# Query projection: full unrolling of the token turns, double-buffered transposed activations, next-turn normalisation pulled forward, weight low parts moved to GpSimd

A Trainium2 kernel in raw Bass, reviewed for correctness before it was run.

## The reference

~~~python
import numpy as np
import jax
import jax.numpy as jnp
def _softmax(x, axis=-1):
    return jax.nn.softmax(x, axis=axis)
def _gelu(x):
    return jax.nn.gelu(x, approximate=True)
def _silu(x):
    return jax.nn.silu(x)
def _sigmoid(x):
    return jax.nn.sigmoid(x)
def _layernorm(x, axis=-1, eps=1e-05):
    m = jnp.mean(x, axis=axis, keepdims=True)
    v = jnp.var(x, axis=axis, keepdims=True)
    return (x - m) / jnp.sqrt(v + eps)
def _scatter_add(tgt, idx, src, axis=0):
    return tgt.at[idx].add(src)
def _segment_sum(src, seg, n):
    return jax.ops.segment_sum(src, seg, n)
kernel_name = 'mk_perceiver_d1_seqx_r2_850773'
def setup_inputs(seed: int=0):
    np.random.seed(seed)
    _w = jnp.asarray
    def _rec_inputs():
        import jax
        import jax.numpy as jnp
        _rk = jax.random.key(seed)
        x = -0.0002928 + 1 * jax.random.normal(jax.random.fold_in(_rk, 1), (64, 32, 512), jnp.float32)
        _lenS = 32 - jax.random.randint(jax.random.fold_in(_rk, 7), (64,), 0, max(1, 32 // 4) + 1, jnp.int32)
        _lenS2 = 257 - jax.random.randint(jax.random.fold_in(_rk, 8), (64,), 0, max(1, 257 // 4) + 1, jnp.int32)
        _ctx_1024P = jax.random.normal(jax.random.fold_in(_rk, 11), (64, 16, 512), jnp.float32)
        _ctx_1024c = jax.random.dirichlet(jax.random.fold_in(_rk, 511), 0.3 * jnp.ones((16,), jnp.float32), (64, 257))
        _ctx_1024t = jnp.einsum('bsk,bkd->bsd', _ctx_1024c, _ctx_1024P)
        _ctx_1024t = _ctx_1024t * jax.lax.rsqrt(jnp.mean(jnp.square(_ctx_1024t)) + 1e-12) * 0.953939
        ctx_1024 = 4.13588e-05 + 0.999923 * (_ctx_1024t + 0.3 * jax.random.normal(jax.random.fold_in(_rk, 611), (64, 257, 512), jnp.float32))
        return (x, ctx_1024)
    x, ctx_1024 = _rec_inputs()
    def _L0_xattn_setup():
        import jax, jax.numpy as jnp
        import numpy as np
        DIM = 512
        NUM_HEADS = 16
        DIM_HEAD = 64
        INNER = NUM_HEADS * DIM_HEAD
        SCALE = DIM_HEAD ** (-0.5)
        def _layernorm(x, gamma, beta, eps=1e-05):
            mu = jnp.mean(x, axis=-1, keepdims=True)
            var = jnp.mean(jnp.square(x - mu), axis=-1, keepdims=True)
            return (x - mu) * jax.lax.rsqrt(var + eps) * gamma + beta
        key = jax.random.key(seed)
        ks = jax.random.split(key, 8)
        B, SQ, SK = (2, 1024, 2048)
        x = jax.random.normal(ks[0], (B, SQ, DIM), dtype=jnp.float32)
        context = jax.random.normal(ks[1], (B, SK, DIM), dtype=jnp.float32)
        ln_gamma = jnp.ones((DIM,), jnp.float32)
        ln_beta = jnp.zeros((DIM,), jnp.float32)
        w_q = jax.random.normal(ks[2], (DIM, INNER), dtype=jnp.float32) / np.sqrt(DIM)
        w_kv = jax.random.normal(ks[3], (DIM, 2 * INNER), dtype=jnp.float32) / np.sqrt(DIM)
        w_out = jax.random.normal(ks[4], (INNER, DIM), dtype=jnp.float32) / np.sqrt(INNER)
        b_out = jnp.zeros((DIM,), jnp.float32)
        gate = jnp.array([0.5], jnp.float32)
        return {'x': x, 'context': context, 'ln_gamma': ln_gamma, 'ln_beta': ln_beta, 'w_q': w_q, 'w_kv': w_kv, 'w_out': w_out, 'b_out': b_out, 'gate': gate}
    _L0_xattn_all = _L0_xattn_setup()
    _L0_xattn_in = {k: v for k, v in _L0_xattn_all.items() if k in ('ln_gamma', 'ln_beta', 'w_q', 'w_kv', 'w_out', 'b_out', 'gate')}
    del _L0_xattn_all
    def _L0_attn_setup():
        import jax, jax.numpy as jnp
        import numpy as np
        DIMS = 512
        HEADS = 16
        HEAD_DIM = DIMS // HEADS
        key = jax.random.key(seed)
        k_x, k_q, k_k, k_v = jax.random.split(key, 4)
        scale = 1.0 / np.sqrt(DIMS)
        return {'input_seq_embs': jax.random.normal(k_x, (4, 2048, DIMS), dtype=jnp.float32), 'W_Q': jax.random.normal(k_q, (DIMS, DIMS), dtype=jnp.float32) * scale, 'W_K': jax.random.normal(k_k, (DIMS, DIMS), dtype=jnp.float32) * scale, 'W_V': jax.random.normal(k_v, (DIMS, DIMS), dtype=jnp.float32) * scale}
    _L0_attn_all = _L0_attn_setup()
    _L0_attn_in = {k: v for k, v in _L0_attn_all.items() if k in ('W_Q', 'W_K', 'W_V')}
    del _L0_attn_all
    def _L0_ffn_setup():
        import jax, jax.numpy as jnp
        import numpy as np
        DIM = 512
        HIDDEN = 1536
        SCALE = 1.0 / 127.0
        def _dequant(w_int, dtype):
            return w_int.astype(dtype) * jnp.asarray(SCALE, dtype)
        key = jax.random.key(seed)
        k_x, k_g, k_u, k_d = jax.random.split(key, 4)
        x = jax.random.normal(k_x, (4, 1024, DIM), dtype=jnp.float32)
        w_gate = jax.random.randint(k_g, (HIDDEN, DIM), -127, 128, dtype=jnp.int32)
        w_up = jax.random.randint(k_u, (HIDDEN, DIM), -127, 128, dtype=jnp.int32)
        w_down = jax.random.randint(k_d, (DIM, HIDDEN), -127, 128, dtype=jnp.int32)
        return {'x': x, 'w_gate': w_gate, 'w_up': w_up, 'w_down': w_down}
    _L0_ffn_all = _L0_ffn_setup()
    _L0_ffn_in = {k: v for k, v in _L0_ffn_all.items() if k in ('w_gate', 'w_up', 'w_down')}
    del _L0_ffn_all
    return {'x': x, 'ctx_1024': ctx_1024, 'L0_xattn_ln_gamma': _L0_xattn_in['ln_gamma'], 'L0_xattn_ln_beta': _L0_xattn_in['ln_beta'], 'L0_xattn_w_q': _L0_xattn_in['w_q'], 'L0_xattn_w_kv': _L0_xattn_in['w_kv'], 'L0_xattn_w_out': _L0_xattn_in['w_out'], 'L0_xattn_b_out': _L0_xattn_in['b_out'], 'L0_xattn_gate': _L0_xattn_in['gate'], 'L0_attn_W_Q': _L0_attn_in['W_Q'], 'L0_attn_W_K': _L0_attn_in['W_K'], 'L0_attn_W_V': _L0_attn_in['W_V'], 'L0_ffn_w_gate': _L0_ffn_in['w_gate'], 'L0_ffn_w_up': _L0_ffn_in['w_up'], 'L0_ffn_w_down': _L0_ffn_in['w_down']}
def reference(x, ctx_1024, L0_xattn_ln_gamma, L0_xattn_ln_beta, L0_xattn_w_q, L0_xattn_w_kv, L0_xattn_w_out, L0_xattn_b_out, L0_xattn_gate, L0_attn_W_Q, L0_attn_W_K, L0_attn_W_V, L0_ffn_w_gate, L0_ffn_w_up, L0_ffn_w_down):
    import jax
    import jax.numpy as jnp
    def _L0_xattn_ref(x, context, ln_gamma, ln_beta, w_q, w_kv, w_out, b_out, gate):
        import jax, jax.numpy as jnp
        import numpy as np
        DIM = 512
        NUM_HEADS = 16
        DIM_HEAD = 64
        INNER = NUM_HEADS * DIM_HEAD
        SCALE = DIM_HEAD ** (-0.5)
        def _layernorm(x, gamma, beta, eps=1e-05):
            mu = jnp.mean(x, axis=-1, keepdims=True)
            var = jnp.mean(jnp.square(x - mu), axis=-1, keepdims=True)
            return (x - mu) * jax.lax.rsqrt(var + eps) * gamma + beta
        B, SQ, _ = x.shape
        SK = context.shape[1]
        xn = _layernorm(x, ln_gamma, ln_beta)
        q = (xn @ w_q).reshape(B, SQ, NUM_HEADS, DIM_HEAD)
        kv = context @ w_kv
        k, v = jnp.split(kv, 2, axis=-1)
        k = k.reshape(B, SK, NUM_HEADS, DIM_HEAD)
        v = v.reshape(B, SK, NUM_HEADS, DIM_HEAD)
        scores = jnp.einsum('bqhd,bkhd->bhqk', q * SCALE, k)
        attn = jax.nn.softmax(scores, axis=-1)
        out = jnp.einsum('bhqk,bkhd->bqhd', attn, v).reshape(B, SQ, INNER)
        out = out @ w_out + b_out
        return out * jnp.tanh(gate[0])
    def _L0_attn_ref(input_seq_embs, W_Q, W_K, W_V):
        import jax, jax.numpy as jnp
        import numpy as np
        DIMS = 512
        HEADS = 16
        HEAD_DIM = DIMS // HEADS
        B, L, d = input_seq_embs.shape
        H, hd = (HEADS, HEAD_DIM)
        Q = (input_seq_embs @ W_Q.T).reshape(B, L, H, hd)
        K = (input_seq_embs @ W_K.T).reshape(B, L, H, hd)
        V = (input_seq_embs @ W_V.T).reshape(B, L, H, hd)
        sK = jax.nn.softmax(jnp.swapaxes(K, -1, -2), axis=-1)
        tran_V = jnp.einsum('bldh,blhe->blde', sK, V)
        out = jnp.einsum('blhd,blde->blhe', jax.nn.softmax(Q, axis=-1), tran_V)
        return out.reshape(B, L, d)
    def _L0_ffn_ref(x, w_gate, w_up, w_down):
        import jax, jax.numpy as jnp
        import numpy as np
        DIM = 512
        HIDDEN = 1536
        SCALE = 1.0 / 127.0
        def _dequant(w_int, dtype):
            return w_int.astype(dtype) * jnp.asarray(SCALE, dtype)
        wg = _dequant(w_gate, x.dtype)
        wu = _dequant(w_up, x.dtype)
        wd = _dequant(w_down, x.dtype)
        gate = jnp.einsum('bsd,hd->bsh', x, wg)
        up = jnp.einsum('bsd,hd->bsh', x, wu)
        h = jax.nn.silu(gate) * up
        return jnp.einsum('bsh,dh->bsd', h, wd)
    x = x + _L0_xattn_ref(_layernorm(x, axis=-1), ctx_1024, L0_xattn_ln_gamma, L0_xattn_ln_beta, L0_xattn_w_q, L0_xattn_w_kv, L0_xattn_w_out, L0_xattn_b_out, L0_xattn_gate)
    x = x + _L0_attn_ref(_layernorm(x, axis=-1), L0_attn_W_Q, L0_attn_W_K, L0_attn_W_V)
    x = x + _L0_ffn_ref(_layernorm(x, axis=-1), L0_ffn_w_gate, L0_ffn_w_up, L0_ffn_w_down)
    return x
_drawn_inputs = setup_inputs
def setup_inputs(seed=0):
    import zlib
    import numpy as np
    out = dict(_drawn_inputs(seed))
    spreads = {'L0_xattn_ln_gamma': (1.0, 0.55),
     'L0_xattn_ln_beta': (0.0, 0.578),
     'L0_xattn_b_out': (0.0, 0.1)}
    factors = {}
    for name, (base, spread) in spreads.items():
        noise = np.random.default_rng([zlib.crc32(name.encode()), seed]).standard_normal(out[name].shape)
        drawn = base * np.exp(spread * noise) if base else spread * noise
        out[name] = jnp.asarray(drawn.astype(out[name].dtype))
    for name, factor in factors.items():
        out[name] = (out[name] * factor).astype(out[name].dtype)
    return out
~~~

## The kernel before

This version passed the check below.

Parts that the change does not touch are left out, as marked.

~~~python
from contextlib import ExitStack
import concourse.bass as bass
from concourse import mybir
ALU = mybir.AluOpType
ACT = mybir.ActivationFunctionType
F32 = mybir.dt.float32
F32R = mybir.dt.float32r
AX_X = mybir.AxisListType.X
P = 128
EPS = 1e-5
class Count:
    def __init__(self, sem, per, credit=0):
        self.sem, self.per, self.credit = sem, per, credit
    def at(self, turn, n):
        first = turn if isinstance(turn, int) else turn.min_val
        assert first * self.per + self.credit + n > 0
        return turn * self.per + (self.credit + n)
class Chain:
    def __init__(self, eng, sem, turn, per, before=0):
        self.eng, self.sem, self.turn, self.per, self.n = eng, sem, turn, per, before
    def step(self, ins):
        self.n += 1
        ins.then_inc(self.sem, 1)
        self.eng.wait_ge(self.sem, self.turn * self.per + self.n)
class Scope:
    def __init__(self, nc, ctx, name):
        self.nc, self.ctx, self.name = nc, ctx, name
    def sb(self, name, shape, dt=F32):
        return self.ctx.enter_context(self.nc.sbuf_tensor(f"{self.name}_{name}", shape, dt))
    def pair(self, name, shape):
        return self.sb(name + "_hi", shape, F32R), self.sb(name + "_lo", shape, F32R)
    def psum(self):
        return self.ctx.enter_context(self.nc.psum_tensor(f"{self.name}_ps", [P, 8, 512], F32))
    def sem(self, name):
        return self.ctx.enter_context(self.nc.semaphore(f"{self.name}_{name}"))
# ... lines 36 to 39 left out
def three(pe, out, lhs, rhs, start, stop):
    pe.matmul(out, lhs[0], rhs[0], start=start, stop=False)
    pe.matmul(out, lhs[0], rhs[1], start=False, stop=False)
    return pe.matmul(out, lhs[1], rhs[0], start=False, stop=stop)
class WeightSplit:
    RING = 6
    def __init__(self, s, pieces, width, dt=F32, scale=1.0):
        self.pieces, self.scale = pieces, scale
        self.raw = [s.sb(f"raw{i}", [P, width], dt) for i in range(self.RING)]
        self.loaded = [s.sem(f"w_loaded{i}") for i in range(self.RING)]
        self.hi_done, self.lo_done = s.sem("w_hi_done"), s.sem("w_lo_done")
    def load(self, eng, numbers):
        for n in numbers:
            if n >= self.RING:
                eng.wait_ge(self.lo_done, n - self.RING + 1)
            eng.dma_start(self.raw[n % self.RING][:, :], self.pieces[n][0]).then_inc(self.loaded[n % self.RING], 16)
    def round(self, act, numbers):
        for n in numbers:
            act.wait_ge(self.loaded[n % self.RING], 16 * (n // self.RING + 1))
            act.activation(self.pieces[n][1], self.raw[n % self.RING][:, :], ACT.Copy, scale=self.scale)\
                .then_inc(self.hi_done, 1)
    def split(self, dve, numbers):
        for n in numbers:
            dve.wait_ge(self.loaded[n % self.RING], 16 * (n // self.RING + 1))
            dve.wait_ge(self.hi_done, n + 1)
            dve.scalar_tensor_tensor(self.pieces[n][2], self.raw[n % self.RING][:, :], self.scale,
                                     f32(self.pieces[n][1]), ALU.mult, ALU.subtract).then_inc(self.lo_done, 1)
def load_split(nc, name, pieces, width):
    with ExitStack() as ctx:
        s = Scope(nc, ctx, name)
        weights, numbers = WeightSplit(s, pieces, width), range(len(pieces))
        block = ctx.enter_context(nc.Block())
        @block.sync
        def _(sp):
            weights.load(sp, numbers)
        @block.scalar
        def _(act):
            weights.round(act, numbers)
        @block.vector
        def _(dve):
            weights.split(dve, numbers)
def norm_moments(dve, chain, src, stats, moments, shifted, tiles, asked):
    for i in range(tiles):
        ins = dve.bn_stats(stats[:, i, :], src[:, i, :])
    chain.step(ins)
    dve.memset(shifted[:, 0:tiles], EPS)
    for i in range(tiles):
        ins = dve.bn_aggr(moments[:, i, :], stats[:, i, :])
    chain.step(ins)
    dve.tensor_tensor(shifted[:, 0:tiles], shifted[:, 0:tiles], moments[:, 0:tiles, 1], ALU.add)\
        .then_inc(asked.sem, 1)
def norm_scale(dve, dst, src, moments, rstd, tiles):
    for i in range(tiles):
        ins = dve.tensor_scalar(dst[:, i, :], src[:, i, :], moments[:, i, 0:1], rstd[:, i:i + 1],
                                ALU.subtract, ALU.mult)
    return ins
def project_queries(nc, ahead, x, gamma, beta, wq, q_dram, identity, scale):
    tokens, dim = x.shape
    inner = wq.shape[1]
    DC, PAIRS, TT = dim // P, inner // P, 4
    N = TT * P
    TURNS = tokens // N
    with ExitStack() as ctx:
        s = Scope(nc, ctx, "q")
        w = s.pair("wq", [P, DC * inner])
        wsrc = wq.rearrange("(c p) n -> c p n", p=P)
        pieces = []
        for c in range(DC):
            for h in range(inner // dim):
                a = c * inner + h * dim
                pieces.append((wsrc[c, :, h * dim:(h + 1) * dim], w[0][:, a:a + dim], w[1][:, a:a + dim]))
        weights = WeightSplit(s, pieces, dim)
        wt = [t[:, :].rearrange("p (c n) -> p c n", c=DC) for t in w]
        xin, xn, xn2 = s.sb("xin", [P, TT, dim]), s.sb("xn", [P, TT, dim]), s.sb("xn2", [P, TT, dim])
        stats, moments = s.sb("stats", [P, TT, 6]), s.sb("moments", [P, TT, 2])
        shifted, rstd, power = s.sb("shifted", [P, TT]), s.sb("rstd", [P, TT]), s.sb("power", [P, TT])
        ident = s.sb("ident", [P, P])
        g, b = s.sb("gamma", [P, DC]), s.sb("beta", [P, DC])
        affine = s.sb("affine", [P, DC, N])
        xT = s.pair("xT", [P, DC, N])
        q = s.sb("q", [P, PAIRS, N])
        ps = s.psum()
        once, x_loaded, q_stored = s.sem("once"), s.count("x_loaded", 16), [s.count(f"q_stored{m}", 16, 16)
                                                                               for m in range(PAIRS // 2)]
        normed, early = s.count("normed", 1), s.sem("early")
        DVE_STEPS = 5
        dve_chain = s.sem("dve_chain")
        var_ready, rstd_done, power_set = s.count("var_ready", 2), s.count("rstd_done", 2), s.sem("power_set")
        turned, affine_done = s.count("turned", DC), s.count("affine_done", DC, 0)
        xhi_done, xlo_done = s.count("xhi_done", DC), s.count("xlo_done", DC)
        q_ready, q_done = s.count("q_ready", PAIRS), s.count("q_done", PAIRS)
        block = ctx.enter_context(nc.Block())
        @block.sync
        def _(sp):
            def load(tokens_of):
                sp.dma_start(xin[:, :, :], x[tokens_of, :].rearrange("(i p) d -> p i d", p=P))\
                    .then_inc(x_loaded.sem, 16)
            load(bass.ds(0, N))
            sp.dma_start(ident[:, :], identity).then_inc(once, 16)
            sp.dma_start(g[:, :], gamma).then_inc(once, 16)
            sp.dma_start(b[:, :], beta).then_inc(once, 16)
            weights.load(sp, range(len(pieces)))
            sp.wait_ge(normed.sem, normed.at(0, 1))
            load(bass.ds(N, N))
            sp.dma_start(ahead.wk[:, :, :], ahead.wk_src).then_inc(early, 16)
            sp.dma_start(ahead.w_v[:, :, :], ahead.wv_src).then_inc(early, 16)
            sp.dma_start(ahead.raw_T[:, :, :], ahead.T_src).then_inc(early, 16)
            sp.dma_start(ahead.raw_n[:, :, :], ahead.n_src).then_inc(early, 16)
            with sp.Fori(1, TURNS - 1) as t:
                sp.wait_ge(normed.sem, normed.at(t, 1))
                load(bass.ds(t * N + N, N))
            for done in q_stored:
                sp.wait_ge(done.sem, done.at(0, 16))
            sp.dma_start(ahead.q[:, :, :], q_dram[:, :, 0:P]).then_inc(early, 16)
            sp.wait_ge(early, 80)
        @block.gpsimd
        def _(pool):
            pool.memset(power[:, :], -0.5).then_inc(power_set, 1)
            pool.wait_ge(power_set, 1)
            with pool.Fori(0, TURNS) as t:
                for k in range(2):
                    pool.wait_ge(var_ready.sem, var_ready.at(t, k + 1))
                    pool.tensor_tensor(rstd[:, :], shifted[:, :], power[:, :], ALU.pow).then_inc(rstd_done.sem, 1)
        @block.vector
        def _(dve):
            def norm_parts(t, ahead, chain):
                def first_moments():
                    dve.wait_ge(x_loaded.sem, x_loaded.at(t, 16 * (ahead + 1)))
                    norm_moments(dve, chain, xin, stats, moments, shifted, TT, var_ready)
                def first_scale():
                    dve.wait_ge(rstd_done.sem, rstd_done.at(t, 2 * ahead + 1))
                    chain.step(norm_scale(dve, xn, xin, moments, rstd, TT))
                def second_moments():
                    norm_moments(dve, chain, xn, stats, moments, shifted, TT, var_ready)
                def second_scale():
                    dve.wait_ge(rstd_done.sem, rstd_done.at(t, 2 * ahead + 2))
                    norm_scale(dve, xn2, xn, moments, rstd, TT).then_inc(normed.sem, 1)
                def affine_part(chunks):
                    for c in chunks:
                        dve.wait_ge(turned.sem, turned.at(t, DC * ahead + c + 1))
                        dve.tensor_scalar(affine[:, c, :], ps[:, c, :], g[:, c:c + 1], b[:, c:c + 1],
                                          ALU.mult, ALU.add).then_inc(affine_done.sem, 1)
                return first_moments, first_scale, second_moments, second_scale, lambda: affine_part(range(DC))
            def turn(t, parts):
                for c in range(DC):
                    dve.wait_ge(xhi_done.sem, xhi_done.at(t, c + 1))
                    dve.tensor_tensor(xT[1][:, c, :], affine[:, c, :], f32(xT[0][:, c, :]), ALU.subtract)\
                        .then_inc(xlo_done.sem, 1)
                for part in parts:
                    part()
            dve.wait_ge(once, 48)
            parts = norm_parts(0, 0, Chain(dve, dve_chain, 0, DVE_STEPS))
            half = len(pieces) // 2
            for n, part in enumerate(parts):
                part()
                if n == 0:
                    weights.split(dve, range(half))
                if n == 2:
                    weights.split(dve, range(half, len(pieces)))
            with dve.Fori(0, TURNS - 1) as t:
                chain = Chain(dve, dve_chain, t, DVE_STEPS, DVE_STEPS)
                turn(t, norm_parts(t, 1, chain))
                assert chain.n == 2 * DVE_STEPS
            turn(TURNS - 1, ())
        @block.scalar
        def _(act):
            for done in q_stored:
                act.sem_inc(done.sem, 16)
            weights.round(act, range(len(pieces)))
            with act.Fori(0, TURNS) as t:
                def store(m):
                    act.wait_ge(q_done.sem, q_done.at(t, 2 * m + 2))
                    act.dma_start(q_dram[:, 2 * m:2 * m + 2, bass.ds(t * N, N)], q[:, 2 * m:2 * m + 2, :])\
                        .then_inc(q_stored[m].sem, 16)
                for c in range(DC):
                    act.wait_ge(affine_done.sem, affine_done.at(t, c + 1))
                    act.activation(xT[0][:, c, :], affine[:, c, :], ACT.Copy).then_inc(xhi_done.sem, 1)
                for j in range(PAIRS):
                    act.wait_ge(q_ready.sem, q_ready.at(t, j + 1))
                    if j % 2 == 0:
                        act.wait_ge(q_stored[j // 2].sem, q_stored[j // 2].at(t, 0))
                    act.activation(q[:, j, :], ps[:, 4 + j % 4, :], ACT.Copy, scale=scale).then_inc(q_done.sem, 1)
                    if j % 2 == 0 and j > 0:
                        store(j // 2 - 1)
                store(PAIRS // 2 - 1)
            for done in q_stored:
                act.wait_ge(done.sem, 16 * TURNS + 16)
        @block.tensor
        def _(pe):
            def turn_x(t, ahead):
                pe.wait_ge(normed.sem, normed.at(t, ahead + 1))
                for c in range(DC):
                    for i in range(TT):
                        mm = pe.transpose(ps[:, c, i * P:(i + 1) * P], xn2[:, i, c * P:(c + 1) * P], ident[:, :])
                    mm.then_inc(turned.sem, 1)
            def turn(t, more):
                for j in range(PAIRS):
                    if j >= 4:
                        pe.wait_ge(q_done.sem, q_done.at(t, j - 3))
                    for c in range(DC):
                        if j == 0:
                            pe.wait_ge(xlo_done.sem, xlo_done.at(t, c + 1))
                        mm = three(pe, ps[:, 4 + j % 4, :], [a[:, c, j * P:(j + 1) * P] for a in wt],
                                   [a[:, c, :] for a in xT], c == 0, c == DC - 1)
                    mm.then_inc(q_ready.sem, 1)
                    if j == PAIRS - 2 and more:
                        turn_x(t, 1)
            pe.wait_ge(once, 48)
            turn_x(0, 0)
            pe.wait_ge(weights.lo_done, len(pieces))
            with pe.Fori(0, TURNS - 1) as t:
                turn(t, True)
            turn(TURNS - 1, False)
def cross_attention(nc, ahead, ctx_nat, ctx_T, last_T, q_dram, v_dram, o_hi, o_lo, identity, heads):
    B, SK, dim = ctx_nat.shape
    inner = v_dram.shape[1]
    DC, PAIRS = dim // P, inner // P
    tokens = q_dram.shape[2]
    SQ = tokens // B
    GB = P // SQ
    TURNS = B // GB
    KT = SK // P
    SKE = SK + 1
    HT = P // SQ
    TILES = heads // HT
    HE = inner // heads
    assert SK == KT * P + 1 and TILES == 4 and DC == 4 and KT == 2 and 2 * HE == P
    with ExitStack() as ctx:
        s = Scope(nc, ctx, "x")
        wk, w_v, q, raw_n, raw_T = ahead.wk, ahead.w_v, ahead.q, ahead.raw_n, ahead.raw_T
        fold = s.pair("fold", [P, DC, GB, heads * SQ])
        mix = s.sb("mix", [P, DC, GB, heads * SQ])
        cn = [s.pair(f"cn{i}", [P, KT, dim]) for i in range(2)]
        cT = [s.pair(f"cT{i}", [P, DC, SKE]) for i in range(2)]
        prob = s.sb("prob", [P, TILES, SKE])
        pT = [s.pair(f"pT{i}", [P, KT, heads * SQ]) for i in range(2)]
        last_p = s.sb("last_p", [P, heads, GB, SQ])
        last_v = s.sb("last_v", [P, inner // 2])
        last_z = s.sb("last_z", [P, GB, TILES, GB])
        o = s.pair("o", [P, PAIRS // 2, P])
        ident = s.sb("ident", [P, P])
        negmax, total, share = s.sb("negmax", [P, TILES]), s.sb("total", [P, TILES]), s.sb("share", [P, TILES])
        ps = s.psum()
        S_BANK, T_BANK, L_BANK, M_BANK = (0, 1, 2, 5), (3, 4), 5, (6, 7)
        O_BANK = (6, 7)
        A, B2, C = (0, 1), (2, 5), (3, 4)
        FOLD_BANK = (A, B2, C, A, B2, C, C, C)
        FOLD_AFTER = {3: 2, 4: 4, 5: 6, 6: 12, 7: 14}
        once, cleared = s.sem("once"), s.sem("cleared")
        q_loaded, v_loaded = s.count("q_loaded", 16), s.count("v_loaded", 32)
        n_loaded, T_loaded = s.count("n_loaded", 16 * GB), s.count("T_loaded", 16 * GB)
        nhi_done, Thi_done = s.count("nhi_done", GB), s.count("Thi_done", GB)
        nlo_done, Tlo_done = s.count("nlo_done", GB), s.count("Tlo_done", GB)
        fold_ready = s.count("fold_ready", PAIRS)
        fold_hi, fold_lo = s.count("fold_hi", 2 * PAIRS), s.count("fold_lo", 2 * PAIRS)
        scores_ready = s.count("scores_ready", GB * TILES)
        max_done, exp_done = s.count("max_done", GB * TILES), s.count("exp_done", GB * TILES)
        share_done, probs_ready = s.count("share_done", GB * TILES), s.count("probs_ready", GB * TILES)
        last_ready = s.count("last_ready", GB)
        turned, last_turned = s.count("turned", GB * KT), s.count("last_turned", GB)
        pT_hi, pT_lo = s.count("pT_hi", GB * KT), s.count("pT_lo", GB * KT)
        last_copy = s.count("last_copy", GB)
# ... lines 302 to 308 left out
        def of_head(a, h):
            return a[:, :, :, h * SQ:(h + 1) * SQ].rearrange("p c b n -> p (c b) n")
        @block.sync
        def _(sp):
# ... lines 313 to 317 left out
            def load_q(t, ahead):
                sp.dma_start(q[:, :, :], q_dram[:, :, bass.ds((t + ahead) * P, P)]).then_inc(q_loaded.sem, 16)
            def load_v(t, m):
                sp.wait_ge(o_ready.sem, o_ready.at(t, m))
# ... lines 322 to 328 left out
            def turn(t, more):
# ... lines 330 to 347 left out
                store_out(t, 1)
            sp.dma_start(ident[:, :], identity).then_inc(once, 16)
            sp.dma_start(lT, last_T.rearrange("(c p) b -> p c b", p=P)).then_inc(l_loaded, 16)
            for done in (T_loaded, q_loaded, n_loaded):
# ... lines 352 to 366 left out
        def _(pool):
            def low_T(t, b):
                pool.wait_ge(Thi_done.sem, Thi_done.at(t, b + 1))
                pool.tensor_tensor(cT[b % 2][1][:, :, 0:SK], raw_T[:, :, :], f32(cT[b % 2][0][:, :, 0:SK]),
                                   ALU.subtract).then_inc(Tlo_done.sem, 1)
            def low_n(t, b):
                pool.wait_ge(nhi_done.sem, nhi_done.at(t, b + 1))
                pool.tensor_tensor(cn[b % 2][1][:, :, :], raw_n[:, :, :], f32(cn[b % 2][0][:, :, :]),
                                   ALU.subtract).then_inc(nlo_done.sem, 1)
            def normalise(t, b):
                for i in range(TILES):
                    pool.wait_ge(share_done.sem, share_done.at(t, b * TILES + i + 1))
# ... lines 379 to 406 left out
        def _(pe):
# ... lines 408 to 442 left out
            def turn_probs(t, b):
                for i in range(TILES):
                    pe.wait_ge(probs_ready.sem, probs_ready.at(t, b * TILES + i + 1))
                    for k in range(KT):
                        mm = pe.transpose(ps[:, T_BANK[k], i * P:(i + 1) * P], prob[:, i, k * P:(k + 1) * P], ident[:, :])
                        if i == TILES - 1:
                            mm.then_inc(turned.sem, 1)
                pe.wait_ge(last_ready.sem, last_ready.at(t, b + 1))
                for i in range(TILES):
# ... lines 452 to 516 left out
            for j in range(PAIRS):
                fold_pair(0, 0, j)
                if j == 2:
                    last_values()
            pe.wait_ge(once, 16)
            pe.wait_ge(cleared, 1)
            for i in range(TILES):
# ... lines 524 to 529 left out
        def _(dve):
# ... lines 531 to 551 left out
            def low_fold(t, ahead, j):
                for h in range(2):
# ... lines 554 to 556 left out
                    dve.tensor_tensor(lo, ps[:, FOLD_BANK[j][h], :].rearrange("p (c n) -> p c n", n=SQ), f32(hi),
                                      ALU.subtract).then_inc(fold_lo.sem, 1)
            def low_out(t, m):
                dve.wait_ge(o_hi_done.sem, o_hi_done.at(t, m + 1))
                dve.tensor_tensor(o[1][:, :, :], ps[:, O_BANK[m], :].rearrange("p (j n) -> p j n", n=P),
                                  f32(o[0][:, :, :]), ALU.subtract).then_inc(o_lo_done.sem, 1)
            def turn(t, more):
                for b in range(GB - 1):
# ... lines 565 to 604 left out
        def _(act):
            def high_T(t, b):
                act.wait_ge(T_loaded.sem, T_loaded.at(t, 16 * (b + 1)))
                if b >= 2:
                    act.wait_ge(scores_ready.sem, scores_ready.at(t, (b - 1) * TILES))
                act.activation(cT[b % 2][0][:, :, 0:SK], raw_T[:, :, :], ACT.Copy).then_inc(Thi_done.sem, 1)
            def high_n(t, b):
                act.wait_ge(n_loaded.sem, n_loaded.at(t, 16 * (b + 1)))
                if b >= 2:
                    act.wait_ge(mixed.sem, mixed.at(t, (b - 1) * DC))
                act.activation(cn[b % 2][0][:, :, :], raw_n[:, :, :], ACT.Copy).then_inc(nhi_done.sem, 1)
            def exps(t, b, i):
                act.wait_ge(max_done.sem, max_done.at(t, b * TILES + i + 1))
                act.activation(prob[:, i, 0:SK], ps[:, S_BANK[i], 0:SK], ACT.Exp,
                               bias=negmax[:, i:i + 1], accum_out=total[:, i:i + 1]).then_inc(exp_done.sem, 1)
            def high_probs(t, b):
                for k in range(KT):
                    act.wait_ge(turned.sem, turned.at(t, b * KT + k + 1))
                    act.activation(pT[b % 2][0][:, k, :], ps[:, T_BANK[k], :], ACT.Copy).then_inc(pT_hi.sem, 1)
                act.wait_ge(last_turned.sem, last_turned.at(t, b + 1))
                act.activation(last_p[0:GB, :, b, :], ps[0:GB, L_BANK, :].rearrange("p (h q) -> p h q", q=SQ), ACT.Copy)\
# ... lines 626 to 666 left out
            act.wait_ge(v_ready, 2)
            act.activation(all_last, ps[0:B, M_BANK[0]:M_BANK[0] + 2, :], ACT.Copy).then_inc(v_copied, 1)
            act.wait_ge(v_copied, 1)
            act.dma_start(v_dram.rearrange("b (h n) -> b h n", h=2), all_last).then_inc(v_stored, 16)
# ... lines 671 to 677 left out
def head_attention(nc, x, out_w, bias, gate, wqkv, o_hi, o_lo, x2, identity, same_token):
    tokens, dim = x.shape
    PAIRS, DC, TT = out_w.shape[0] // P, dim // P, 4
    TURNS = tokens // (TT * P)
    H, HD = 16, dim // 16
    R, G, GT = P // HD, 4, 8
    with ExitStack() as ctx:
# ... lines 685 to 713 left out
        Y, Q, XT, K, OUT, V, VT, DOTS = 0, 0, 1, 2, 2, 3, 3, 4
        once, power_set, tanh_done, bias_done = s.sem("once"), s.sem("power_set"), s.sem("tanh_done"), s.sem("bias_done")
        in_loaded = [s.count(f"in_loaded{i}", 48 * TT // 2) for i in range(2)]
        NORM_STEPS, SOFTMAX_STEPS = 2, 5
        DVE_STEPS = (NORM_STEPS + SOFTMAX_STEPS) * TT
        DVE_BEFORE = 3 * NORM_STEPS + 2 * SOFTMAX_STEPS
# ... lines 720 to 734 left out
        def there(t, i):
            return not isinstance(t, int) or 0 <= t * TT + i < TURNS * TT
        def all_steps(eng, step):
            for i in (-1, 0, 1):
                step(0, i)
# ... lines 740 to 745 left out
        def _(sp):
            def load(t, i):
                n = t * (TT * P) + i * P
                for dst, src in zip(oT[i % 2], (o_hi, o_lo)):
                    sp.dma_start(f32(dst[:, :, :]), src[:, :, bass.ds(n, P)].rearrange("j p n -> p j n"))\
                        .then_inc(in_loaded[i % 2].sem, 16)
                sp.dma_start(xin[i % 2][:, :], x[bass.ds(n, P), :]).then_inc(in_loaded[i % 2].sem, 16)
            def step(t, i):
                if there(t, i + 2) and i >= 0:
                    sp.wait_ge(y_ready.sem, y_ready.at(t, i + 1))
# ... lines 756 to 761 left out
            for dst, src in ((ident[:, :], identity), (mask[:, :], same_token),
                             (gated_bias[:, :], bias.partition_broadcast(P)), (gate_b[:, :], gate.partition_broadcast(P))):
                sp.dma_start(dst, src).then_inc(once, 16)
            w_split.load(sp, range(PAIRS))
            load(0, 0)
# ... lines 767 to 772 left out
        def _(pool):
            def add_bias(t, i):
                pool.wait_ge(in_loaded[i % 2].sem, in_loaded[i % 2].at(t, 48 * (i // 2 + 1)))
                pool.tensor_tensor(xin[i % 2][:, :], xin[i % 2][:, :], gated_bias[:, :], ALU.add).then_inc(biased.sem, 1)
            def step(t, i):
                if there(t, i + 1):
                    pool.wait_ge(var_ready.sem, var_ready.at(t, i + 2))
                    pool.tensor_tensor(rstd[:, :], shifted[:, :], power[:, :], ALU.pow).then_inc(rstd_done.sem, 1)
                if there(t, i - 1):
                    pool.wait_ge(o_done.sem, o_done.at(t, i))
# ... lines 783 to 796 left out
        def _(pe):
            def step(t, i):
                if there(t, i):
                    pe.wait_ge(normed.sem, normed.at(t, i + 1))
                    for c in range(DC):
                        mm = pe.transpose(ps[:, XT, c * P:(c + 1) * P], xn[:, 0, c * P:(c + 1) * P], ident[:, :])
                    mm.then_inc(x_turned.sem, 1)
                    pe.wait_ge(w_split.lo_done, len(pieces))
                    pe.wait_ge(xlo_done.sem, xlo_done.at(t, i + 1))
                    for k, bank, done in ((0, Q, q_ready), (1, K, k_ready), (2, V, v_ready)):
# ... lines 807 to 834 left out
                if there(t, i):
# ... lines 836 to 841 left out
                    for u in range(G):
                        for r in range(R):
# ... lines 844 to 846 left out
                            if u == G - 1:
                                mm.then_inc(dots_ready.sem, 1)
            pe.wait_ge(once, 64)
            pe.wait_ge(w_split.lo_done, PAIRS)
            all_steps(pe, step)
        @block.scalar
        def _(act):
            def step(t, i):
                if there(t, i):
                    act.wait_ge(x_turned.sem, x_turned.at(t, i + 1))
                    act.activation(xT[0][:, :], ps[:, XT, :], ACT.Copy).then_inc(xhi_done.sem, 1)
                    for src, shift, done in ((qs, q_shift, q_exp), (ks, k_shift, k_exp)):
                        act.wait_ge(shift.sem, shift.at(t, i + 1))
# ... lines 860 to 863 left out
            act.sem_inc(rows_done.sem, 1)
            act.wait_ge(once, 64)
            act.activation(tanh_b[:, :], gate_b[:, :], ACT.Tanh).then_inc(tanh_done, 1)
            w_split.round(act, ALL)
            all_steps(act, step)
        @block.vector
        def _(dve):
# ... lines 871 to 882 left out
            def softmaxes(t, i, chain):
                dve.wait_ge(q_ready.sem, q_ready.at(t, i + 1))
                chain.step(dve.tensor_reduce(qmax[:, :], by_head(ps[:, Q, :]), AX_X, ALU.max))
                dve.tensor_tensor(by_head(qs[:, :]), by_head(ps[:, Q, :]), each_head(qmax[:, :]), ALU.subtract)\
# ... lines 887 to 901 left out
                dve.transpose(by_group(kT[:, :]), blocks(ks[:, :])).then_inc(kT_done.sem, 1)
            def step(t, i, chain):
                if there(t, i):
                    dve.wait_ge(xhi_done.sem, xhi_done.at(t, i + 1))
                    dve.tensor_tensor(xT[1][:, :], ps[:, XT, :], f32(xT[0][:, :]), ALU.subtract)\
                        .then_inc(xlo_done.sem, 1)
                if there(t, i - 1):
                    for r in range(R):
                        dve.wait_ge(dots_ready.sem, dots_ready.at(t, R * (i - 1) + r + 1))
                        dve.tensor_tensor(weights[:, r, :].rearrange("p (u n) -> p u n", u=G),
                                          ps[:, DOTS + r, :].rearrange("p (u n) -> p u n", u=G),
                                          mask[:, :].rearrange("p (u n) -> p u n", u=1).to_broadcast([P, G, P]),
                                          ALU.mult).then_inc(masked.sem, 1)
                if there(t, i):
                    softmaxes(t, i, chain)
                if there(t, i + 1):
# ... lines 918 to 921 left out
                    dve.scalar_tensor_tensor(x1[n % 4][:, :], ps[:, Y, :], tanh_b[:, 0:1], xin[n % 2][:, :], ALU.mult,
                                             ALU.add).then_inc(x1_done.sem, 1)
                    dve.wait_ge(x1_done.sem, x1_done.at(t, n + 1))
                    src = x1[n % 4][:, :].rearrange("p (i d) -> p i d", i=1)
# ... lines 926 to 930 left out
                if there(t, i + 1):
                    dve.wait_ge(rstd_done.sem, rstd_done.at(t, n + 1))
                    norm_scale(dve, xn, src, moments, rstd, 1).then_inc(normed.sem, 1)
            dve.sem_inc(o_done.sem, 2)
            dve.wait_ge(once, 64)
            dve.wait_ge(tanh_done, 1)
            dve.tensor_scalar(gated_bias[:, :], gated_bias[:, :], tanh_b[:, 0:1], None, ALU.mult).then_inc(bias_done, 1)
            w_split.split(dve, ALL)
            chain = Chain(dve, chain_sem, 0, DVE_STEPS)
# ... lines 940 to 950 left out
def gated_mlp(nc, x2, wg, wu, wd, out, identity, scale):
    tokens, dim = x2.shape
    hidden = wg.shape[1]
    DC, HC, TT = dim // P, hidden // P, 4
    N = TT * P
    TURNS = tokens // N
    with ExitStack() as ctx:
# ... lines 958 to 969 left out
        FIRST, ALL = w_split.RING, len(pieces)
        GATE_UP = ALL - HC
# ... lines 972 to 985 left out
        DVE_STEPS = 2
# ... lines 987 to 994 left out
        XT, G, U = 4, 4, 5
        @block.sync
        def _(sp):
            def load(dst, of_turn, done):
                sp.dma_start(dst[:, :, :], x2[bass.ds(of_turn * N, N), :].rearrange("(i p) d -> p i d", p=P))\
                    .then_inc(done.sem, 16)
            def turn(t, more):
                sp.wait_ge(stored.sem, stored.at(t, 0))
                load(y, t, y_loaded)
                if more:
                    sp.wait_ge(turned.sem, turned.at(t, DC))
                    load(xn, t + 1, x_loaded)
                for i in range(TT):
                    sp.wait_ge(y_done.sem, y_done.at(t, i + 1))
                    sp.dma_start(out[bass.ds(t * N + i * P, P), :], y[:, i, :]).then_inc(stored.sem, 16)
            sp.dma_start(ident[:, :], identity).then_inc(once, 16)
            w_split.load(sp, range(FIRST))
            load(xn, 0, x_loaded)
# ... lines 1013 to 1018 left out
        def _(pool):
            pool.memset(power[:, :], -0.5).then_inc(power_set, 1)
            pool.wait_ge(power_set, 1)
            with pool.Fori(0, TURNS) as t:
                pool.wait_ge(var_ready.sem, var_ready.at(t, 1))
                pool.tensor_tensor(rstd[:, :], shifted[:, :], power[:, :], ALU.pow).then_inc(rstd_done.sem, 1)
        @block.vector
        def _(dve):
            def moments_of(t, ahead, chain):
                dve.wait_ge(x_loaded.sem, x_loaded.at(t, 16 * (ahead + 1)))
                norm_moments(dve, chain, xn, stats, moments, shifted, TT, var_ready)
            def norm(t, ahead):
                dve.wait_ge(rstd_done.sem, rstd_done.at(t, ahead + 1))
                norm_scale(dve, xn, xn, moments, rstd, TT).then_inc(normed.sem, 1)
            def split_x(t, ahead):
                for c in range(DC):
                    dve.wait_ge(xhi_done.sem, xhi_done.at(t, DC * ahead + c + 1))
                    dve.tensor_tensor(xT[1][:, c, :], ps[:, XT + c, :], f32(xT[0][:, c, :]), ALU.subtract)\
                        .then_inc(xlo_done.sem, 1)
            def turn(t, more, chain):
# ... lines 1039 to 1056 left out
                for i in range(TT):
                    dve.wait_ge(y_ready.sem, y_ready.at(t, i + 1))
                    dve.tensor_tensor(y[:, i, :], ps[:, i, :], y[:, i, :], ALU.add).then_inc(y_done.sem, 1)
            dve.sem_inc(y_done.sem, 1)
            w_split.split(dve, range(FIRST))
# ... lines 1062 to 1070 left out
        def _(act):
            def round_x(t, ahead):
                for c in range(DC):
                    act.wait_ge(turned.sem, turned.at(t, DC * ahead + c + 1))
                    act.activation(xT[0][:, c, :], ps[:, XT + c, :], ACT.Copy).then_inc(xhi_done.sem, 1)
            def turn(t, more):
                for k in range(HC):
# ... lines 1078 to 1082 left out
                    if k >= 2:
                        act.wait_ge(down_done.sem, down_done.at(t, k - 1))
                    act.activation(h[k % 2][0][:, :], h32[:, :], ACT.Copy).then_inc(hhi_done.sem, 1)
                if more:
                    round_x(t, 1)
# ... lines 1088 to 1095 left out
        def _(pe):
            def turn_x(t, ahead, chunks):
                pe.wait_ge(normed.sem, normed.at(t, ahead + 1))
                for c in chunks:
                    for i in range(TT):
                        mm = pe.transpose(ps[:, XT + c, i * P:(i + 1) * P], xn[:, i, c * P:(c + 1) * P], ident[:, :])
                    mm.then_inc(turned.sem, 1)
            def gate_up(t, k):
                if k >= 2:
# ... lines 1105 to 1112 left out
            def down(t, k):
                pe.wait_ge(hlo_done.sem, hlo_done.at(t, k + 1))
                if k == 0:
                    pe.wait_ge(w_split.lo_done, ALL)
                    pe.wait_ge(y_done.sem, y_done.at(t, 0))
                for i in range(TT):
# ... lines 1119 to 1124 left out
            def turn(t, more):
# ... lines 1126 to 1133 left out
                if more:
                    pe.wait_ge(h_done.sem, h_done.at(t, HC))
                    turn_x(t, 1, (2, 3))
            pe.wait_ge(once, 16)
            turn_x(0, 0, range(DC))
            pe.wait_ge(w_split.lo_done, GATE_UP)
            with pe.Fori(0, TURNS - 1) as t:
                turn(t, True)
            turn(TURNS - 1, False)
class Ahead:
    def __init__(self, nc, ctx, ctx_nat, ctx_T, wkT, wv, turn):
# ... lines 1145 to 1147 left out
        DC, PAIRS, KT = dim // P, inner // P, SK // P
# ... lines 1149 to 1154 left out
def build(nc, x, ctx_nat, ctx_T, last_T, gamma, beta, wq, wkT, wv, w_out, b_out, gate, aq, ak, av, wg, wu, wd,
# ... lines 1156 to 1158 left out
    B = ctx_nat.shape[0]
    def scratch(name, shape, dt=F32):
        return nc.dram_tensor(name, shape, dt, kind="Internal").ap()
# ... lines 1162 to 1165 left out
    HEADS = 16
# ... lines 1167 to 1172 left out
def kernel(**inputs):
# ... lines 1174 to 1206 left out
    aps = {k: nc.dram_tensor(k, v.shape, mybir.dt.from_np(v.dtype), kind="ExternalInput").ap() for k, v in laid.items()}
    out = nc.dram_tensor("out", [B * SQ, dim], F32, kind="ExternalOutput").ap()
# ... lines 1209 to 1212 left out
~~~

## The change

The query projection should overlap the preparation of the next 512 tokens with the projection of the current ones. The dynamic loops become Python loops. The split activations `xT` get two buffers, and both the transposes (PE) and the rounding (ACT) of turn t+1 are issued at pair 5 of turn t. GpSimd takes over the low halves of the query weights, and the pieces are reordered by output half so that TensorE can begin once the first four are split.

~~~diff
--- before.py
+++ after.py
@@ -103,10 +103,10 @@
         s = Scope(nc, ctx, "q")
         w = s.pair("wq", [P, DC * inner])
         wsrc = wq.rearrange("(c p) n -> c p n", p=P)
         pieces = []
-        for c in range(DC):
-            for h in range(inner // dim):
+        for h in range(inner // dim):
+            for c in range(DC):
                 a = c * inner + h * dim
                 pieces.append((wsrc[c, :, h * dim:(h + 1) * dim], w[0][:, a:a + dim], w[1][:, a:a + dim]))
         weights = WeightSplit(s, pieces, dim)
         wt = [t[:, :].rearrange("p (c n) -> p c n", c=DC) for t in w]
@@ -115,9 +115,9 @@
         shifted, rstd, power = s.sb("shifted", [P, TT]), s.sb("rstd", [P, TT]), s.sb("power", [P, TT])
         ident = s.sb("ident", [P, P])
         g, b = s.sb("gamma", [P, DC]), s.sb("beta", [P, DC])
         affine = s.sb("affine", [P, DC, N])
-        xT = s.pair("xT", [P, DC, N])
+        xT = [s.pair(f"xT{i}", [P, DC, N]) for i in range(2)]
         q = s.sb("q", [P, PAIRS, N])
         ps = s.psum()
         once, x_loaded, q_stored = s.sem("once"), s.count("x_loaded", 16), [s.count(f"q_stored{m}", 16, 16)
                                                                                for m in range(PAIRS // 2)]
@@ -144,113 +144,106 @@
             sp.dma_start(ahead.wk[:, :, :], ahead.wk_src).then_inc(early, 16)
             sp.dma_start(ahead.w_v[:, :, :], ahead.wv_src).then_inc(early, 16)
             sp.dma_start(ahead.raw_T[:, :, :], ahead.T_src).then_inc(early, 16)
             sp.dma_start(ahead.raw_n[:, :, :], ahead.n_src).then_inc(early, 16)
-            with sp.Fori(1, TURNS - 1) as t:
+            for t in range(1, TURNS - 1):
                 sp.wait_ge(normed.sem, normed.at(t, 1))
-                load(bass.ds(t * N + N, N))
+                load(slice(t * N + N, t * N + 2 * N))
             for done in q_stored:
                 sp.wait_ge(done.sem, done.at(0, 16))
             sp.dma_start(ahead.q[:, :, :], q_dram[:, :, 0:P]).then_inc(early, 16)
             sp.wait_ge(early, 80)
         @block.gpsimd
         def _(pool):
             pool.memset(power[:, :], -0.5).then_inc(power_set, 1)
             pool.wait_ge(power_set, 1)
-            with pool.Fori(0, TURNS) as t:
+            for t in range(TURNS):
                 for k in range(2):
                     pool.wait_ge(var_ready.sem, var_ready.at(t, k + 1))
                     pool.tensor_tensor(rstd[:, :], shifted[:, :], power[:, :], ALU.pow).then_inc(rstd_done.sem, 1)
+                    if t == 0:
+                        for n in range(2) if k == 0 else range(2, len(pieces)):
+                            pool.wait_ge(weights.hi_done, n + 1)
+                            pool.tensor_tensor(pieces[n][2], weights.raw[n % weights.RING][:, :], f32(pieces[n][1]),
+                                               ALU.subtract).then_inc(weights.lo_done, 1)
         @block.vector
         def _(dve):
-            def norm_parts(t, ahead, chain):
-                def first_moments():
-                    dve.wait_ge(x_loaded.sem, x_loaded.at(t, 16 * (ahead + 1)))
-                    norm_moments(dve, chain, xin, stats, moments, shifted, TT, var_ready)
-                def first_scale():
-                    dve.wait_ge(rstd_done.sem, rstd_done.at(t, 2 * ahead + 1))
-                    chain.step(norm_scale(dve, xn, xin, moments, rstd, TT))
-                def second_moments():
-                    norm_moments(dve, chain, xn, stats, moments, shifted, TT, var_ready)
-                def second_scale():
-                    dve.wait_ge(rstd_done.sem, rstd_done.at(t, 2 * ahead + 2))
-                    norm_scale(dve, xn2, xn, moments, rstd, TT).then_inc(normed.sem, 1)
-                def affine_part(chunks):
-                    for c in chunks:
-                        dve.wait_ge(turned.sem, turned.at(t, DC * ahead + c + 1))
-                        dve.tensor_scalar(affine[:, c, :], ps[:, c, :], g[:, c:c + 1], b[:, c:c + 1],
-                                          ALU.mult, ALU.add).then_inc(affine_done.sem, 1)
-                return first_moments, first_scale, second_moments, second_scale, lambda: affine_part(range(DC))
-            def turn(t, parts):
+            def normalise(t, chain):
+                dve.wait_ge(x_loaded.sem, x_loaded.at(t, 16))
+                norm_moments(dve, chain, xin, stats, moments, shifted, TT, var_ready)
+                dve.wait_ge(rstd_done.sem, rstd_done.at(t, 1))
+                chain.step(norm_scale(dve, xn, xin, moments, rstd, TT))
+                norm_moments(dve, chain, xn, stats, moments, shifted, TT, var_ready)
+                dve.wait_ge(rstd_done.sem, rstd_done.at(t, 2))
+                norm_scale(dve, xn2, xn, moments, rstd, TT).then_inc(normed.sem, 1)
+            def split_x(t):
+                for c in range(DC):
+                    dve.wait_ge(turned.sem, turned.at(t, c + 1))
+                    dve.tensor_scalar(affine[:, c, :], ps[:, c, :], g[:, c:c + 1], b[:, c:c + 1],
+                                      ALU.mult, ALU.add).then_inc(affine_done.sem, 1)
                 for c in range(DC):
                     dve.wait_ge(xhi_done.sem, xhi_done.at(t, c + 1))
-                    dve.tensor_tensor(xT[1][:, c, :], affine[:, c, :], f32(xT[0][:, c, :]), ALU.subtract)\
+                    dve.tensor_tensor(xT[t % 2][1][:, c, :], affine[:, c, :], f32(xT[t % 2][0][:, c, :]), ALU.subtract)\
                         .then_inc(xlo_done.sem, 1)
-                for part in parts:
-                    part()
             dve.wait_ge(once, 48)
-            parts = norm_parts(0, 0, Chain(dve, dve_chain, 0, DVE_STEPS))
-            half = len(pieces) // 2
-            for n, part in enumerate(parts):
-                part()
-                if n == 0:
-                    weights.split(dve, range(half))
-                if n == 2:
-                    weights.split(dve, range(half, len(pieces)))
-            with dve.Fori(0, TURNS - 1) as t:
-                chain = Chain(dve, dve_chain, t, DVE_STEPS, DVE_STEPS)
-                turn(t, norm_parts(t, 1, chain))
-                assert chain.n == 2 * DVE_STEPS
-            turn(TURNS - 1, ())
+            for t in range(TURNS):
+                normalise(t, Chain(dve, dve_chain, t, DVE_STEPS))
+                split_x(t)
         @block.scalar
         def _(act):
             for done in q_stored:
                 act.sem_inc(done.sem, 16)
             weights.round(act, range(len(pieces)))
-            with act.Fori(0, TURNS) as t:
+            def high_x(t):
+                for c in range(DC):
+                    act.wait_ge(affine_done.sem, affine_done.at(t, c + 1))
+                    if t >= 2:
+                        act.wait_ge(q_ready.sem, q_ready.at(t - 1, 0))
+                    act.activation(xT[t % 2][0][:, c, :], affine[:, c, :], ACT.Copy).then_inc(xhi_done.sem, 1)
+            high_x(0)
+            for t in range(TURNS):
                 def store(m):
                     act.wait_ge(q_done.sem, q_done.at(t, 2 * m + 2))
-                    act.dma_start(q_dram[:, 2 * m:2 * m + 2, bass.ds(t * N, N)], q[:, 2 * m:2 * m + 2, :])\
+                    act.dma_start(q_dram[:, 2 * m:2 * m + 2, t * N:t * N + N], q[:, 2 * m:2 * m + 2, :])\
                         .then_inc(q_stored[m].sem, 16)
-                for c in range(DC):
-                    act.wait_ge(affine_done.sem, affine_done.at(t, c + 1))
-                    act.activation(xT[0][:, c, :], affine[:, c, :], ACT.Copy).then_inc(xhi_done.sem, 1)
                 for j in range(PAIRS):
                     act.wait_ge(q_ready.sem, q_ready.at(t, j + 1))
                     if j % 2 == 0:
                         act.wait_ge(q_stored[j // 2].sem, q_stored[j // 2].at(t, 0))
                     act.activation(q[:, j, :], ps[:, 4 + j % 4, :], ACT.Copy, scale=scale).then_inc(q_done.sem, 1)
                     if j % 2 == 0 and j > 0:
                         store(j // 2 - 1)
+                    if j == 5 and t + 1 < TURNS:
+                        high_x(t + 1)
                 store(PAIRS // 2 - 1)
             for done in q_stored:
                 act.wait_ge(done.sem, 16 * TURNS + 16)
         @block.tensor
         def _(pe):
-            def turn_x(t, ahead):
-                pe.wait_ge(normed.sem, normed.at(t, ahead + 1))
+            def turn_x(t):
+                pe.wait_ge(normed.sem, normed.at(t, 1))
                 for c in range(DC):
+                    if t > 0:
+                        pe.wait_ge(affine_done.sem, affine_done.at(t - 1, c + 1))
                     for i in range(TT):
                         mm = pe.transpose(ps[:, c, i * P:(i + 1) * P], xn2[:, i, c * P:(c + 1) * P], ident[:, :])
                     mm.then_inc(turned.sem, 1)
-            def turn(t, more):
+            pe.wait_ge(once, 48)
+            turn_x(0)
+            for t in range(TURNS):
                 for j in range(PAIRS):
                     if j >= 4:
                         pe.wait_ge(q_done.sem, q_done.at(t, j - 3))
+                    if j == 5 and t + 1 < TURNS:
+                        turn_x(t + 1)
+                    if t == 0 and j % 4 == 0:
+                        pe.wait_ge(weights.lo_done, j + 4)
                     for c in range(DC):
                         if j == 0:
                             pe.wait_ge(xlo_done.sem, xlo_done.at(t, c + 1))
                         mm = three(pe, ps[:, 4 + j % 4, :], [a[:, c, j * P:(j + 1) * P] for a in wt],
-                                   [a[:, c, :] for a in xT], c == 0, c == DC - 1)
+                                   [a[:, c, :] for a in xT[t % 2]], c == 0, c == DC - 1)
                     mm.then_inc(q_ready.sem, 1)
-                    if j == PAIRS - 2 and more:
-                        turn_x(t, 1)
-            pe.wait_ge(once, 48)
-            turn_x(0, 0)
-            pe.wait_ge(weights.lo_done, len(pieces))
-            with pe.Fori(0, TURNS - 1) as t:
-                turn(t, True)
-            turn(TURNS - 1, False)
 def cross_attention(nc, ahead, ctx_nat, ctx_T, last_T, q_dram, v_dram, o_hi, o_lo, identity, heads):
     B, SK, dim = ctx_nat.shape
     inner = v_dram.shape[1]
     DC, PAIRS = dim // P, inner // P
~~~

## The check

The check is the build for the chip, then a run in the instruction-level simulator with its race detector on. The run must end, and the outputs must be finite and agree with the reference within bounds. The ways it can end:

A. it passes
B. a data race: two accesses to the same memory (SBUF, PSUM or DRAM) that nothing orders, a PSUM bank conflict among them
C. a semaphore race: a wait that different increments can meet, or an increment or clear that is not ordered with a wait and can change what the wait sees
D. deadlock or hang: instructions wait on each other for ever, whether the build finds the cycle, the simulator stops, or the run times out
E. NaN or inf turns up in an output or on the way
F. wrong values: finite, but they differ from the reference by more than the check allows
G. a read of memory that was never written or still holds another tile's data, or an access out of bounds
H. the build refuses the kernel: no space, an operand or instruction that the hardware rules do not allow, or a check of the builder such as low-precision accumulation
I. the chip stops the program with an error

## The review, before the run

The constants are tokens = 2048, N = 512, TURNS = 4, DC = 4, PAIRS = 8 and 8 weight pieces over 6 raw slots.

**Weights.** Pieces 0–3 now cover columns 0–511 of every chunk, which is what pairs 0–3 read. `pe.wait_ge(weights.lo_done, j + 4)` gives 4 at j = 0 and 8 at j = 4, so this is right. GpSimd waits only on `hi_done`, but ACT waited on `loaded` first, so the order is transitive. `low_T` in cross attention does the same. Loads 6 and 7 need `lo_done` 1 and 2. GpSimd gives both in its k = 0 pass, before it waits for the second `var_ready`, so there is no cycle. The scale is 1.0, so a plain subtract is correct.

**Normalisation.** `Chain` makes 2 + 1 + 2 = 5 steps per turn, matching `DVE_STEPS`. `x_loaded` reaches 64 over four loads and the waits are 16t + 16. `shifted` and `rstd` are guarded by `var_ready` and `rstd_done`. `xn2` is rewritten only after DVE has waited for all four `turned` counts of the previous turn.

**Banks 0–3.** `turn_x(t)` waits on `affine_done.at(t - 1, c + 1)` before it overwrites bank c. Safe.

**affine and xT.** DVE rewrites `affine` after waiting on all of the previous turn's `xhi_done`. `xT[t % 2]` is rewritten after `q_ready.at(t - 1, 0)`, which means every matmul of turn t-2 has finished. The low half inherits that order through `xhi_done`. Safe.

**q and stores.** `q_stored` starts with a credit of 16, and the final wait of 80 matches 16 + 4·16. Safe.

**Deadlock.** `turn_x(t + 1)` comes before pair 5's matmuls on PE, and `high_x(t + 1)` comes after pair 5's copy on ACT. PE pairs 6 and 7 need only `q_done` 3 and 4 of the turn, which ACT has already given. No cycle.

**SBUF.** The phase's own tiles come to about 125 KiB with the second `xT`. The `ahead` tiles, estimated near 44 KiB, still leave room.

**Banks 4–7.** This is the place to trust least. Pair j writes `ps[:, 4 + j % 4, :]`, and the only explicit guard for reuse is `if j >= 4: pe.wait_ge(q_done.sem, q_done.at(t, j - 3))`. Pairs 0–3 of a later turn have no wait on `q_done`.

Before the change the guard was implied. ACT did the `xhi` roundings at the start of turn t, after all eight query copies of turn t-1. The `xlo_done` wait at j = 0 therefore proved that all four banks had been read.

Now ACT runs `high_x(t + 1)` right after the copy of j = 5. At j = 0 of turn t+1, the chain `xlo_done` → `xhi_done` proves only that copies 0–5 of turn t have finished.

- j = 0 reuses bank 4, last read by copy 4: ordered.
- j = 1 reuses bank 5, last read by copy 5: ordered.
- j = 2 reuses bank 6, last read by copy 6: nothing orders it.
- j = 3 reuses bank 7, last read by copy 7: nothing orders it.

Copies 6 and 7 follow `high_x` in ACT's program order, and ACT may also wait on `q_stored` before copy 6. Between j = 0 and j = 3 PE waits on nothing else from ACT. The next `q_done` wait is at j = 4, and the next `normed` and `affine_done` waits are at j = 5.

In turn 1 the first matmul into bank 6 can therefore run while ACT still has turn 0's pair 6 to read. The missing waits are `q_done` ≥ 8t − 1 and 8t for j = 2 and j = 3 of turn t.

In likely timing ACT finishes several microseconds earlier, so the values would probably be right. A detector that goes by ordering still reports the pair. The Trainium skill's PSUM page says a TensorE write and a ScalarE read of one bank and quadrant at the same time is a collision that the hardware does not arbitrate.

**Numerics.** The arithmetic is unchanged.

Chances: A 8%, B 84%, C 2%, D 2%, E 0.5%, F 1.5%, G 0.5%, H 1%, I 0.5%.

Forecast: B

## The result

The version failed with a data race.

~~~text
PsumBankConflict: PSUM bank conflict (core 0): PE WRITE(q_ps) and the earlier Activation READ(q_ps) both use PSUM bank 6, partitions 0-31, and nothing orders them: the earlier instruction is Activation instruction #25 and engine PE is only synchronized with Activation instructions through #24. Two engines may not access one 2048-byte PSUM bank within the same 32-partition quadrant at the same time, reads included and whether or not their bytes overlap (here partitions 0-127 on Activation and 0-127 on PE): the bank is one single-ported RAM per partition and the hardware does not arbitrate. On trn2 the NEFF runs to completion and NRT reports TRAINIUM_NC_ERROR_TYPE_PSUM_COLLISION (NRT_EXEC_COMPLETED_WITH_ERR, code 1004), a colliding read can return corrupted data and a colliding Activation or DVE write is mostly dropped; measured for every pairing of a PE write, an Activation read or write and a DVE read or write in one block, clean across quadrants and across banks. Order the two with a semaphore wait, or put them on different banks. (neuron-cc's scheduler fences such pairs, in a pass concourse does not run; Tile serializes the accesses to each PSUM bank.)
Prior Instruction I-388 : ACT Activation wait:S[q_q_stored3]>=16 out=[dt.float32@q_q_set+3072:[[4096, 128], [1, 512]]] in=[dt.float32@q_ps_set+3072:[[4096, 128], [1, 512]], 0, 0.125, 0] func=ActivationFunctionType.Copy  update:S[q_q_done]++1
Current Instruction I-682 :  PE Matmult out=[dt.float32@q_ps_set+3072:[[4096, 128], [1, 512]]] in=[dt.float32r@q_xT1_hi_set:[[2048, 128], [1, 512]], dt.float32r@q_wq_hi_set+256:[[4096, 128], [1, 128]]] start_tensor_calc=True stop_tensor_calc=False tile_size=(128, 128) tile_position=(0, 0) 
~~~

## The repair

A later version passed the same check. Against the failing version:

~~~diff
--- before.py
+++ after.py
@@ -190,20 +190,18 @@
                 split_x(t)
         @block.scalar
         def _(act):
             for done in q_stored:
                 act.sem_inc(done.sem, 16)
             weights.round(act, range(len(pieces)))
             def high_x(t):
                 for c in range(DC):
                     act.wait_ge(affine_done.sem, affine_done.at(t, c + 1))
-                    if t >= 2:
-                        act.wait_ge(q_ready.sem, q_ready.at(t - 1, 0))
                     act.activation(xT[t % 2][0][:, c, :], affine[:, c, :], ACT.Copy).then_inc(xhi_done.sem, 1)
             high_x(0)
             for t in range(TURNS):
                 def store(m):
                     act.wait_ge(q_done.sem, q_done.at(t, 2 * m + 2))
                     act.dma_start(q_dram[:, 2 * m:2 * m + 2, t * N:t * N + N], q[:, 2 * m:2 * m + 2, :])\
                         .then_inc(q_stored[m].sem, 16)
                 for j in range(PAIRS):
                     act.wait_ge(q_ready.sem, q_ready.at(t, j + 1))
@@ -225,19 +223,19 @@
                     if t > 0:
                         pe.wait_ge(affine_done.sem, affine_done.at(t - 1, c + 1))
                     for i in range(TT):
                         mm = pe.transpose(ps[:, c, i * P:(i + 1) * P], xn2[:, i, c * P:(c + 1) * P], ident[:, :])
                     mm.then_inc(turned.sem, 1)
             pe.wait_ge(once, 48)
             turn_x(0)
             for t in range(TURNS):
                 for j in range(PAIRS):
-                    if j >= 4:
+                    if t > 0 or j >= 4:
                         pe.wait_ge(q_done.sem, q_done.at(t, j - 3))
                     if j == 5 and t + 1 < TURNS:
                         turn_x(t + 1)
                     if t == 0 and j % 4 == 0:
                         pe.wait_ge(weights.lo_done, j + 4)
                     for c in range(DC):
                         if j == 0:
                             pe.wait_ge(xlo_done.sem, xlo_done.at(t, c + 1))
                         mm = three(pe, ps[:, 4 + j % 4, :], [a[:, c, j * P:(j + 1) * P] for a in wt],
~~~

## Which parts matter

Each of these was run through the same check:

- only the part of the repair at lines 199 to 200 (from `if t >= 2:`) of the failing version: failed with a data race, as before
- only the part of the repair at lines 234 to 234 (from `if j >= 4:`) of the failing version: passed the check

## Why

The fault is a missing wait on banks 6 and 7 of `ps`, uncovered by moving one block of ACT work.

Pair j of every turn writes `ps[:, 4 + j % 4, :]`, and ACT copies that bank out into `q`. PE's explicit guard for reuse is `if j >= 4:` followed by `pe.wait_ge(q_done.sem, q_done.at(t, j - 3))`. It covers pairs 4–7 within a turn. It does not cover pairs 0–3 of a later turn, which reuse the banks of pairs 4–7 of the turn before.

The version before had the same `if j >= 4:` and passed. There ACT ran the `xhi_done` roundings of turn t at the top of its loop body, after all eight copies of turn t-1. At j = 0 PE waits for `xlo_done`, which DVE raises only after `xhi_done`, which ACT raises in program order after those copies. So the wait for the activations also proved that banks 4–7 had been read.

The change calls `high_x(t + 1)` inside `if j == 5 and t + 1 < TURNS:`. The roundings of turn t+1 now come after copies 0–5 of turn t and before copies 6 and 7. The same `xlo_done` wait now proves six copies instead of eight. Pairs 0 and 1 stay covered, because copies 4 and 5 precede the roundings. Pairs 2 and 3, on banks 6 and 7, do not.

The tool's message shows this pair:

- The earlier instruction waits for `S[q_q_stored3]>=16`. `q_stored[3].at(t, 0)` is 16t + 16, so t = 0. Its input offset 3072 is 6·512, which is bank 6, and `q_stored[3]` is waited for before the copy at j = 6, so it is copy 6 of turn 0.
- The PE instruction reads `q_xT1_hi`, so the turn is odd. Its weight offset 256 is 2·128, so j = 2. It has `start_tensor_calc=True`, the first matmul of the pair. By the order of the code this is turn 1.
- On ACT, 8 weight roundings, 4 roundings of `high_x(0)`, 6 copies, 2 stores and 4 roundings of `high_x(1)` make 24. Copy 6 is then #25, if activations and DMA starts are what the tool counts. "Only synchronized with Activation instructions through #24" is thus the last rounding of `high_x(1)`.

The repair that counts is the condition `if t > 0 or j >= 4:`. With it PE waits at turn 1 for `q_done` ≥ 5, 6, 7 and 8 at j = 0 to 3. The 7 is raised by copy 6 and the 8 by copy 7. This orders the actual reader before the writer, so it cures the fault rather than hiding it. Run alone, this line passed.

Removing `if t >= 2:` and its `q_ready` wait has nothing to do with the race, and run alone it failed as before. That wait was redundant. ACT enters `high_x(t)` for t ≥ 1 only after waiting for `q_ready.at(t - 1, 6)`, a larger value of the same semaphore.

The tool stopped at bank 6. That pair 3 on bank 7 would be reported too follows from the code, but was not run. A guard on pairs 2 and 3 alone should be enough by the same count; not run. Nor do the runs show whether the race would have changed any value.

## On a chip

The checker's objection is a real hazard, though whether the two accesses meet depends on timing that no run shows. The Trainium skill's PSUM page says that a TensorE write and a ScalarE read at once in one bank and quadrant raise a collision error and can give the reader wrong data; by the code, a matmul that ran wholly before copy 6 would also replace turn 0's result with turn 1's data.

## The review in hindsight

The forecast was right, and the letter matches. What decided it was asking what `xlo_done` at j = 0 really proves after the move: copies 0–5 of the previous turn, not all eight. Checking the four banks one by one against that then singled out j = 2 and j = 3. The waits it named as missing, 8t − 1 and 8t, are the values that the repaired line gives for those pairs.

One note on a step that was right: the review credits the safe reuse of `xT[t % 2]` to `q_ready.at(t - 1, 0)`. That wait adds nothing, since ACT has already waited for `q_ready.at(t - 1, 6)` by then. The conclusion still holds, and the repair deletes the wait.

## What to carry to other kernels

When work is moved earlier within an engine's program, list every wait elsewhere that depended on its old place, including waits on a different buffer. A wait on the completion of a late compute instruction of an in-order engine also covers the compute instructions before it on that engine, though not the transfers of DMAs that the engine started, and moving that instruction up drops whatever it now precedes. For a bank ring reused across turns, check the first uses of each turn against the last reads of the turn before, and give the writer a wait on the reader's own count.
